# A change to a kernel

A Trainium2 kernel in raw Bass. Each change is traced through the code before it is run; then its result is given, and at the end why.

## The inputs

From the reference program:

~~~python
kernel_name = 'mk_perceiver_d2_seqx_r2_3db88a'
~~~

The reference program's inputs, by name, type and shape:

~~~text
x: float32 [4, 128, 512]
ctx_1024: float32 [4, 2048, 512]
mask_BxSxS2_bk1: bool [4, 128, 2048]
L0_xattn_Wq: float32 [512, 512]
L0_xattn_bq: float32 [512]
L0_xattn_Wk: float32 [512, 512]
L0_xattn_bk: float32 [512]
L0_xattn_Wv: float32 [512, 512]
L0_xattn_bv: float32 [512]
L0_xattn_scale: float32 [1, 1, 512]
L0_attn_Wq: float32 [512, 128]
L0_attn_bq: float32 [128]
L0_attn_Wk: float32 [512, 128]
L0_attn_bk: float32 [128]
L0_attn_Wv: float32 [512, 128]
L0_attn_bv: float32 [128]
L0_attn_Wg: float32 [512, 128]
L0_attn_bg: float32 [128]
L0_attn_Wo: float32 [128, 512]
L0_attn_bo: float32 [512]
L0_ffn_w1: float32 [512, 2048]
L0_ffn_b1: float32 [2048]
L0_ffn_w2: float32 [2048, 512]
L0_ffn_b2: float32 [512]
L1_xattn_Wq: float32 [512, 512]
L1_xattn_Wk: float32 [512, 512]
L1_xattn_Wv: float32 [512, 512]
L1_xattn_Wo: float32 [512, 512]
L1_attn_wq: float32 [1024, 512]
L1_attn_wk: float32 [1024, 512]
L1_attn_wv: float32 [1024, 512]
L1_attn_wo: float32 [512, 1024]
L1_ffn_gate_w: float32 [8, 512]
L1_ffn_w1: float32 [8, 512, 1408]
L1_ffn_w2: float32 [8, 1408, 512]
L1_ffn_w3: float32 [8, 512, 1408]
~~~

## The kernel

This version passes the check below. Parts that the changes do not touch are left out, as marked.

~~~python
from contextlib import ExitStack
import numpy as np
import concourse.bass as bass
from concourse import mybir
ALU = mybir.AluOpType
ACT = mybir.ActivationFunctionType
AX = mybir.AxisListType
F32 = mybir.dt.float32
F32R = mybir.dt.float32r
I32 = mybir.dt.int32
BF16 = mybir.dt.bfloat16
U8 = mybir.dt.uint8
# ... lines 13 to 15 left out
class Plan:
    def __init__(self, nc, ctx):
# ... lines 18 to 21 left out
        self.count = {}
        self.seen = {}
    def sem(self, name):
        if name not in self.sems:
            self.sems[name] = self.ctx.enter_context(self.nc.semaphore("s_" + name))
            self.count[name] = 0
    def tick(self, name, ins, by=1):
        self.sem(name)
        ins.then_inc(self.sems[name], by)
        self.count[name] += by
        return (name, self.count[name])
    def need(self, eng, *toks):
        for t in toks:
            if t is None:
                continue
            if isinstance(t, list):
                self.need(eng, *t)
                continue
            if self.seen.get((eng, t[0]), 0) < t[1]:
                self.eng[eng].wait_ge(self.sems[t[0]], t[1])
                self.seen[(eng, t[0])] = t[1]
    def dma(self, eng, name, dst, src):
        return self.tick(name, self.eng[eng].dma_start(dst, src), 16)
def build(nc, I, out, D, stop=99):
    ctx = ExitStack()
    with ctx:
        ctx.enter_context(nc.allow_low_precision(reason="f32r halves of a float32 split"))
        P = Plan(nc, ctx)
        need, tick, dma = P.need, P.tick, P.dma
        pe, act, dve, pool = nc.tensor, nc.scalar, nc.vector, nc.gpsimd
        base = (nc.sbuf_base + 127) // 128 * 128
        low = [base]
        def keep(name, shape, dt=F32):
            n = int(np.prod(shape[1:])) * (2 if dt == BF16 else 4)
            t = nc.alloc_sbuf_tensor_at(name, shape, dt, offset=low[0])
            low[0] += (n + 63) // 64 * 64
            return t
        class Region:
            def __init__(self, at):
                self.at = at
            def __call__(self, name, shape, dt=F32):
                n = int(np.prod(shape[1:])) * (2 if dt == BF16 else 4)
                t = nc.alloc_sbuf_tensor_at(name, shape, dt, offset=self.at)
                self.at += (n + 63) // 64 * 64
                assert self.at <= nc.sbuf_usable_end, (name, self.at)
                return t
        bank = [ctx.enter_context(nc.psum_tensor(f"bank{i}", [128, 512], F32)) for i in range(8)]
        free = [None] * 8
        def f(ap):
            return ap.bitcast(F32)
# ... lines 72 to 74 left out
            pe.matmul(o, ah, bl, start=False, stop=False, skip_group_check=skip)
            return pe.matmul(o, al, bh, start=False, stop=stop, skip_group_check=skip)
        X = keep("X", [128, 4, 512])
        yt_at = low[0]
        YT = keep("YT", [128, 4, 512])
# ... lines 80 to 86 stand in the diff
        BNS = keep("BNS", [128, 4, 6])
        MV = keep("MV", [128, 4, 2])
        yn_at = low[0]
        YN = keep("YN", [128, 2, 512])
        fixed = low[0]
        x_tok = [None] * 4
        yt_readers = []
        st = {"yn": [None, None]}
        def norm_rate(b):
            need("dve", x_tok[b])
            t = tick("dve", dve.bn_stats(BNS[:, b, :], X[:, b, :]))
# ... lines 98 to 100 left out
            t = tick("dve", dve.tensor_scalar(SM[:, b:b + 1], MV[:, b, 1:2], 1e-5, None, ALU.add))
            need("act", t)
            return tick("act", act.activation(SM[:, 4 + b:5 + b], SM[:, b:b + 1], ACT.Sqrt))
        def norm_rows(b, t):
            need("dve", t)
            t = tick("dve", dve.reciprocal(SM[:, 8 + b:9 + b], SM[:, 4 + b:5 + b]))
            need("dve", t, st["yn"][b % 2])
            return tick("dve", dve.tensor_scalar(YN[:, b % 2, :], X[:, b, :], MV[:, b, 0:1], SM[:, 8 + b:9 + b],
                                                 ALU.subtract, ALU.mult))
        def norm_turn(b, t, bk, high=None):
            need("pe", t, t_c, free[bk])
            for c in range(4):
                m = pe.transpose(bank[bk][:, 128 * c:128 * c + 128], YN[:, b % 2, 128 * c:128 * c + 128], IDN[:])
            t = tick("pe", m)
            st["yn"][b % 2] = t
            need("act", t, *yt_readers)
            cs, o = slice(128 * b, 128 * b + 128), bank[bk][:].rearrange("p (c t) -> p c t", c=4)
            t = tick("act", act.copy((YT if high is None else high)[:, :, cs], o))
            if high is not None:
                need("dve", t, *yt_readers)
                t = tick("dve", dve.tensor_tensor(YTL[:, :, cs], o, f(high[:, :, cs]), ALU.subtract))
            free[bk] = t
            return t
        def layernorm(b, bk=None):
            return norm_turn(b, norm_rows(b, norm_rate(b)), b % 2 if bk is None else bk)
        def layernorm_all(bg, high=None):
# ... lines 127 to 130 left out
            for b in range(4):
                t_y.append(norm_turn(b, t_n[b], b % 2, high))
# ... lines 133 to 142 left out
        BV = R("BV", [128, 512])
# ... lines 144 to 157 left out
        FA = R("FA", [128, NF + 1, 512])
        FB = R("FB", [128, NF + 1, 512])
        FH = R("FH", [128, NF, 512], F32R)
        FL = R("FL", [128, NF, 512], F32R)
# ... lines 162 to 169 left out
        RR = R("RR", [128, 72])
# ... lines 171 to 197 left out
        x_tok = [dma("sp", "ldx", X[:], I["x"])] * 4
# ... lines 199 to 208 left out
        for dst, k in ((GWT, "gw"), (GWO, "gwo"), (GBO, "gbo"), (GBV, "gbv"), (GB, "gb"), (GMI, "gm")):
# ... lines 210 to 359 left out
        def scale_tile(F):
            i, s = F.i, F.i % NF
            need("act", F.t_r, *fh_free[s])
            t_hi = tick("act", act.activation(FH[:, s], FA[:, s], ACT.Copy, scale=RR[:, i:i + 1]))
            need("dve", t_hi, *fh_free[s])
            t_lo = tick("dve", dve.scalar_tensor_tensor(out=FL[:, s], in0=FA[:, s], scalar=RR[:, i:i + 1],
# ... lines 366 to 393 left out
        def finish_l0(b, t_kv):
# ... lines 395 to 420 left out
            t_o = tick("pe", m)
            need("dve", t_kb, *st["yn"])
            t = tick("dve", dve.tensor_tensor(YN[:, 0, :], QF[:, b, :], bank[3][:], ALU.mult))
            free[3] = t
            need("dve", t)
            t = tick("dve", dve.tensor_reduce(QK[:, 0, :], YN[:, 0, :].rearrange("p (h d) -> p h d", h=16),
                                              AX.X, ALU.add))
            need("dve", t)
            t = tick("dve", dve.tensor_scalar(QK[:, 1, :], QK[:, 0, :], 1e-6, None, ALU.add))
            need("dve", t)
            t = tick("dve", dve.reciprocal(QK[:, 1, :], QK[:, 1, :]))
            need("dve", t)
            t = tick("dve", dve.tensor_tensor(QK[:, 2, :], QK[:, 1, :], QK[:, 0, :], ALU.mult))
            yield
            need("dve", t, t_o)
            h16 = lambda ap: ap.rearrange("p (h d) -> p h d", h=16)
            t = tick("dve", dve.tensor_tensor(h16(YN[:, 0, :]), h16(bank[2][:]),
                                              QK[:, 1, :].unsqueeze(2).broadcast_to([128, 16, 32]), ALU.mult))
            free[2] = t
            t2 = tick("dve", dve.tensor_tensor(h16(YN[:, 1, :]), h16(BV[:]),
                                               QK[:, 2, :].unsqueeze(2).broadcast_to([128, 16, 32]), ALU.mult))
            yield
            need("dve", t, t2)
            t = tick("dve", dve.tensor_tensor(X[:, b, :], X[:, b, :], YN[:, 0, :], ALU.add))
            need("dve", t)
            t = tick("dve", dve.tensor_tensor(X[:, b, :], X[:, b, :], YN[:, 1, :], ALU.add))
            x_tok[b] = t
            st["yn"] = [t, t]
            if stop > 1:
                t = norm_rate(b)
                if b < 3:
                    yield
                t = norm_rows(b, t)
                yield
                t_yt[b] = norm_turn(b, t, 2)
        t_yt = [None] * 4
        def so_far():
            return [(n, P.count[n]) for n in ("pe", "act", "dve", "pool")]
# ... lines 459 to 466 left out
        B1.at += 512
        EKH = B1("EKH", [128, 2, 512], F32R)
        EKL = B1("EKL", [128, 2, 512], F32R)
# ... lines 470 to 473 left out
        FF = Region(B1.at)
        W1 = FF("W1", [128, 4, 2048])
        W2 = FF("W2", [128, 16, 512])
        HT = FF("HT", [128, 512])
        HTH = FF("HTH", [128, 2, 512], F32R)
        B1C = FF("B1C", [128, 16])
        B2R = FF("B2R", [128, 512])
# ... lines 481 to 487 stand in the diff
        def split_weights(dst, src, t):
            need("act", t)
            need("dve", t)
            t = tick("act", act.copy(dst[:, 0], src))
            need("dve", t)
            return tick("dve", dve.tensor_tensor(dst[:, 1], src, f(dst[:, 0]), ALU.subtract))
# ... lines 494 to 498 left out
        def bg_split(g):
            s = g % 2
            need("act", bgs["ld"], bgs["free"][s])
            t = tick("act", act.copy(BCH[:, s], BCT[:]))
            need("dve", t)
            bgs["split"] = bgt[g] = tick("dve", dve.tensor_tensor(BCL[:, s], BCT[:], f(BCH[:, s]), ALU.subtract))
        def kv_batch(b):
            for g in range(8 * b, 8 * b + 8):
# ... lines 507 to 511 left out
                for c in range(2):
# ... lines 513 to 515 left out
                    for half in range(2):
                        cs = slice(256 * c + 128 * half, 256 * c + 128 * half + 128)
                        for k in range(4):
                            m = mm3(bank[bk][:, 256 * half:256 * half + 256], (WKT[:, 0, k, cs], WKT[:, 1, k, cs]),
                                    (BCH[:, s, k], BCL[:, s, k]), k == 0, k == 3)
                        if half == 0:
                            yield
                    t = tick("pe", m)
                    need("act", t, bgs["kw"][e])
                    t = tick("act", act.copy(EKH[:, e], bank[bk][:]))
                    need("dve", t, bgs["kw"][e])
                    t2 = tick("dve", dve.tensor_tensor(EKL[:, e], bank[bk][:], f(EKH[:, e]), ALU.subtract))
# ... lines 528 to 535 stand in the diff
                for r in range(2):
                    u = bgs["u"] = bgs["u"] + 1
                    bk = bgs["bank"] + u % 2
                    need("pe", bgs["wv"], free[bk])
                    for k in range(4):
                        cs = slice(128 * r, 128 * r + 128)
                        m = mm3(bank[bk][:], (BCH[:, s, k, cs], BCL[:, s, k, cs]),
                                (WVT[:, 0, k], WVT[:, 1, k]), k == 0, k == 3)
                        if k == 1:
                            yield
# ... lines 546 to 553 left out
                    t = tick("act", act.copy(EV[:, :, r, :, 0, :], hv))
# ... lines 555 to 557 left out
                    if r == 1:
                        need("sp", t)
                        cols = slice(256 * (g % 8), 256 * (g % 8) + 256)
                        bgs["vw"] = dma("sp", "vw", VD[b, :, :, cols].rearrange("g p c -> p g c"),
                                        f(EV[:]).rearrange("p g r h x d -> p g (r h x d)"))
                    yield
            kv_done[b] = [bgs["kw"][0], bgs["kw"][1], bgs["vw"]]
        bgen = [None]
        def bg(n=1):
            for _ in range(n):
                if bgen[0] is not None and next(bgen[0], "end") == "end":
                    bgen[0] = None
        def bg_rest():
            while bgen[0] is not None:
# ... lines 572 to 574 left out
        for i in range(64 + 3):
            if i < 16 and i % 4 == 0:
                side.append(q_side(i // 4))
# ... lines 578 to 589 left out
            if 0 <= i - 3 < 64:
                t_kv = kvtile(F[i - 3])
                if (i - 3) % 16 == 15:
                    side.append(finish_l0((i - 3) // 16, t_kv))
            for x in list(side):
                if next(x, "end") == "end":
# ... lines 596 to 610 left out
        for _ in side.pop():
# ... lines 612 to 629 left out
        for j, bk in enumerate((0, 1, 4)):
# ... lines 631 to 643 left out
        free[1] = t_k
        need("act", t_p[2])
        t_g = tick("act", act.activation(GT0[:], bank[4][:], ACT.Sigmoid, bias=GB[:, 2:3]))
        free[4] = t_g
        need("dve", t_p[0])
        t_qq = tick("dve", dve.tensor_scalar(GQ[:], bank[0][:], GB[:, 0:1], None, ALU.add))
        free[0] = t_qq
# ... lines 651 to 655 left out
        free[5] = t_v
# ... lines 657 to 661 left out
        for lev in range(-1, 7):
# ... lines 663 to 673 left out
            if 0 <= lev < 6:
                sz = 1 << lev
                n = 512 // sz // 2
                src, dst = tt[lev % 2], tt[(lev + 1) % 2]
# ... lines 678 to 694 left out
        free[0] = t
# ... lines 696 to 705 left out
        WT = Region(g_at)
        WO1 = WT("WO1", [128, 8, 512])
# ... lines 708 to 730 left out
        def split_w1(j):
            if j < 16:
                src = W1[:, :, 128 * j:128 * j + 128]
# ... lines 734 to 737 left out
        def split_w2(j):
            need("act", w2s_free[j % 2])
            t = tick("act", act.copy(W2S[:, j % 2, 0], W2[:, j]))
# ... lines 741 to 744 left out
        for j in range(17):
            split_w1(j + 1)
            if j < 16:
# ... lines 748 to 755 left out
                t = tick("act", act.copy(HTH[:, s], HT[:]))
                need("dve", t)
                t_h[j] = tick("dve", dve.tensor_tensor(HTL[:, s], HT[:], f(HTH[:, s]), ALU.subtract))
                if j == 15:
                    yt_readers[:] = [w1s_free[s]]
# ... lines 761 to 763 left out
            if j >= 1:
# ... lines 765 to 767 left out
                for b in range(4):
                    bs = slice(128 * b, 128 * b + 128)
# ... lines 770 to 772 left out
        for b in range(4):
            need("dve", t_y, x_tok[b])
            t = tick("dve", dve.tensor_tensor(X[:, b, :], X[:, b, :], bank[4 + b][:], ALU.add))
            free[4 + b] = t
            need("dve", t)
            x_tok[b] = tick("dve", dve.tensor_tensor(X[:, b, :], X[:, b, :], B2R[:], ALU.add))
        if finish_at(3):
            return
        A = Region(B1.at)
        QS = A("QS", [128, 16, 128], F32R)
        NK = 3
        KST = A("KST", [128, 2, 2048], F32R)
        VG = A("VG", [128, 2, 16, 128], F32R)
        at_t = A.at
        TT = A("TT", [128, 4, 2048])
        al = Region(at_t)
        QH = al("QH", [128, 4, 512], F32R)
        QL = al("QL", [128, 4, 512], F32R)
        NP = 4
        PTH = A("PTH", [128, NP, 512], F32R)
        PTL = A("PTL", [128, NP, 512], F32R)
        assert A.at <= g_at
        A = Region(wq_at)
        MASK = A("MASK", [128, 2, 2048], BF16)
# ... lines 797 to 805 stand in the diff
        KSA = Region(yn_at)("KSA", [128, 1024], F32R)
        KSB = A("KSB", [128, 1024], F32R)
        KEYS = [[KST[:, j, 0:1024], KST[:, j, 1024:2048]] for j in range(2)] + [[KSA[:], KSB[:]]]
        SC1 = float(np.float32(1.0) / np.sqrt(np.float32(32.0)))
        fg = so_far()
# ... lines 811 to 815 left out
        for c in range(4):
            bk = c % 2
            need("pe", free[bk])
            for k in range(4):
                m = pe.matmul(bank[bk][:], WQ1[:, k, 128 * c:128 * c + 128], YT[:, k, :],
                              start=(k == 0), stop=(k == 3))
            t = tick("pe", m)
            need("act", t)
            t1 = tick("act", act.copy(QH[:, c], bank[bk][:]))
            need("dve", t1)
            t2 = free[bk] = tick("dve", dve.tensor_tensor(QL[:, c], bank[bk][:], f(QH[:, c]), ALU.subtract))
            bg(1)
# ... lines 828 to 840 stand in the diff
        vg_free = [None, None]
        t_vl = {}
        tt_free = [[t_qd] * 4 for _ in range(4)]
        pt_free = [None] * 4
        sb_n = 0
        tb_n = 0
        mask_free = [None, None]
        mu_free = None
        t_mk = {}
        t_qs = {}
# ... lines 851 to 859 stand in the diff
                while kv_done[b] is None:
                    bg()
                need("sp", vg_free[g % 2], *kv_done[b])
                t_vl[g] = dma("sp", f"ldv{g % 2}", f(VG[:, g % 2]),
                              VD[b, h // 2].rearrange("p (k d) -> p k d", k=16))
        def load_head(n):
            if n >= 64:
                return
            b, h = n // 16, n % 16
            if h == 0:
                while kv_done[b] is None:
                    bg()
# ... lines 872 to 892 stand in the diff
            nonlocal sb_n
            n, kc = g // 4, g % 4
# ... lines 895 to 901 stand in the diff
            need("pe", free[bk])
            keys = KEYS[ks][kc // 2][0:96, 512 * (kc % 2):512 * (kc % 2) + 512]
            t = tick("pe", pe.matmul(bank[bk][:], QS[0:96, h, :], keys, start=True, stop=True))
            need("dve", t)
            t2 = free[bk] = tick("dve", dve.tensor_tensor_reduce(
                TT[:, sl, 512 * kc:512 * kc + 512], bank[bk][:], MASK[:, b % 2, 512 * kc:512 * kc + 512],
                1.0, NEG, ALU.add, ALU.max, MX[:, n % 4, kc:kc + 1]))
            if kc < 3:
                return
            k_free[ks] = t
# ... lines 912 to 916 left out
            if h == 15:
                mask_free[b % 2] = t2
                if b < 2:
                    load_mask(b + 2)
            need("dve", t2)
            t = tick("dve", dve.tensor_reduce(MX[:, n % 4, 4:5], MX[:, n % 4, 0:4], AX.X, ALU.max))
            need("dve", t)
            t = tick("dve", dve.tensor_scalar(MX[:, n % 4, 5:6], MX[:, n % 4, 4:5], -SC1, None, ALU.mult))
            t_m[n] = t
        def exp_chunk(g):
            n, kc = g // 4, g % 4
            if n >= 64:
                return
            b, h, sl, cs = n // 16, n % 16, n % 4, slice(512 * kc, 512 * kc + 512)
# ... lines 931 to 938 stand in the diff
            p, pc = g // 8, g % 8
            bk, q = 5 + tb_n % 2, g % NP
            tb_n += 1
            need("pe", t_e[(2 * p, pc // 2)], t_e[(2 * p + 1, pc // 2)], t_c, free[bk])
            for j in range(4):
                kt, n = 2 * pc + j // 2, 2 * p + j % 2
                m = pe.transpose(bank[bk][:, 128 * j:128 * j + 128], TT[:, n % 4, 128 * kt:128 * kt + 128], IDN[:])
            t = tick("pe", m)
            if pc % 2:
                tt_free[2 * p % 4][pc // 2] = tt_free[(2 * p + 1) % 4][pc // 2] = t
            need("act", t, pt_free[q])
            t = tick("act", act.copy(PTH[:, q], bank[bk][:]))
# ... lines 951 to 953 left out
        def value_piece(g):
            p, pc, q = g // 8, g % 8, g % NP
            hp = p % 8
            if pc == 0:
# ... lines 958 to 963 stand in the diff
                js = slice(256 * j, 256 * j + 256)
                pe.matmul(bank[vb][:, 0:256], v, PTH[:, q, js], start=(kt == 0), stop=False)
                m = pe.matmul(bank[vb][:, 0:256], v, PTL[:, q, js], start=False, stop=(kt == 15))
            t = pt_free[q] = tick("pe", m)
            if pc < 7:
# ... lines 969 to 1034 stand in the diff
        RC = R("RC", [128, 2, 64])
        CM = R("CM", [128, 128])
        assert R.at <= B1.at
        next_loads = [(WA[:, w, k], I["wqkv"][:, w, k]) for w in range(3) for k in range(4)]
        next_loads += [(WO2[:, 2 * j:2 * j + 2], I["wo2"][:, 2 * j:2 * j + 2]) for j in range(4)]
# ... lines 1040 to 1048 left out
        bgen[0] = (x for b in range(1, 4) for x in kv_batch(b))
# ... lines 1050 to 1052 left out
            if g >= 4:
                exp_chunk(g - 4)
            if g in (4, 8):
                load_vg(g // 4 - 1)
            bg(1)
# ... lines 1058 to 1068 stand in the diff
            if g % 8 != 2:
                bg(1)
            if g < 42 and g % 3 == 0:
                bg(1)
# ... lines 1073 to 1082 stand in the diff
        QR = R("QR", [128, 2, 1024])
        KR = R("KR", [128, 2, 1024])
        VV = R("VV", [128, 2, 1024])
        QT2 = R("QT2", [128, 8, 128])
        KT2 = R("KT2", [128, 8, 128])
# ... lines 1088 to 1094 left out
        assert R.at <= io_at
        TP = Region(io_at)
        IO = TP("IO", [128, 128])
        SLOT = TP("SLOT", [128, 4])
        TRI = TP("TRI", [128, 128])
        GAT = TP("GAT", [128, 4, 8])
        TIE = TP("TIE", [128, 8, 8])
        SCO = TP("SCO", [128, 4, 8])
# ... lines 1103 to 1108 left out
        EW = [TP(f"EW{j}", [128, 2048]) for j in range(2)]
        over = Region(fixed)
        EW += [over(f"EW{j}", [128, 2048]) for j in range(2, 10)]
        NE = len(EW)
        GTILES = [4] * 8 + [3]
        GWIDTH = [512] * 4 + [384] * 2 + [512] * 3
        GAT0 = [sum(t * w for t, w in zip(GTILES[:g], GWIDTH)) for g in range(9)]
        t_ew = {}
        def load_group(q, *toks):
            if q < 72:
                e, g = divmod(q, 9)
# ... lines 1120 to 1126 stand in the diff
        t_yt = [None] * 4
        need("pe", t_wb)
        need("dve", t_wb)
        pr_n = 0
        rt_free = [None, None]
# ... lines 1132 to 1135 left out
        def project(b, w):
# ... lines 1137 to 1139 left out
            for n in range(2):
# ... lines 1141 to 1143 left out
                for k in range(4):
                    m = pe.matmul(bank[bk][:], YT[:, k, 128 * b:128 * b + 128], WA[:, w, k, 512 * n:512 * n + 512],
                                  start=(k == 0), stop=(k == 3))
                t = tick("pe", m)
                if w == 2:
                    need("dve", t, vv_free[s])
                    t_vv[b] = free[bk] = tick("dve", dve.tensor_copy(VV[:, s, 512 * n:512 * n + 512], bank[bk][:]))
                    yt_readers[:] = [t]
                    yield
# ... lines 1153 to 1157 left out
                tick("dve", dve.tensor_tensor(ta, ps, RC[:, 0].unsqueeze(1).broadcast_to([128, 8, 64]), ALU.mult))
                tick("dve", dve.tensor_tensor(tb[:, :, 0:32], ps[:, :, 32:64],
                                              RC[:, 1, 0:32].unsqueeze(1).broadcast_to([128, 8, 32]), ALU.mult))
                t = free[bk] = tick("dve", dve.tensor_tensor(tb[:, :, 32:64], ps[:, :, 0:32],
                                                             RC[:, 1, 32:64].unsqueeze(1).broadcast_to([128, 8, 32]),
                                                             ALU.mult))
                dst, fr, tk = ((QR, qr_free, t_qr), (KR, kr_free, t_kr))[w]
                need("pool", t, fr[s])
                t = tick("pool", pool.tensor_tensor(dst[:, s, 512 * n:512 * n + 512], RT[:, pr_n % 2, 0],
                                                    RT[:, pr_n % 2, 1], ALU.add))
                rt_free[pr_n % 2] = tk[b] = t
                yt_readers[:] = [("pe", P.count["pe"])]
                yield
        tr_n = 0
        def turn(dst, src, blocks, t_src, t_dst_free, engs):
# ... lines 1173 to 1175 left out
            for j0 in range(0, blocks, 4):
# ... lines 1177 to 1179 left out
                for j in range(4):
                    m = pe.transpose(bank[bk][:, 128 * j:128 * j + 128], src(j0 + j), IDN[:])
# ... lines 1182 to 1184 left out
                t = free[bk] = tick(e, (dve.tensor_copy if e == "dve" else act.copy)(dst(j0), bank[bk][:].rearrange("p (a b) -> p a b", a=4)))
# ... lines 1186 to 1188 left out
        def route(b):
# ... lines 1190 to 1220 left out
            own = SCO[:, b, :].unsqueeze(2).broadcast_to([128, 8, 8])
# ... lines 1222 to 1233 left out
        def attend(b, fill):
# ... lines 1235 to 1271 left out
            t_rs = tick("dve", dve.reciprocal(M2[:, 3, :], M2[:, 2, :]))
# ... lines 1273 to 1288 left out
            to, _ = turn(lambda j: OT2[:, j:j + 4, :], lambda j: O2[:, 128 * j:128 * j + 128], 8, t, t_wo, ["act"])
# ... lines 1290 to 1335 left out
        WS = R("WS", [128, NR, 2, 1024], F32R)
# ... lines 1337 to 1371 left out
        free[3] = t
# ... lines 1373 to 1385 left out
        E = P.eng
        count = {eng: {} for eng in ("pe", "act", "dve", "sp")}
# ... lines 1388 to 1391 left out
        def when(eng, e, body, settle=()):
# ... lines 1393 to 1399 left out
            if settle:
                with E[eng].Else():
                    for n in settle:
                        E[eng].drain().then_inc(P.sems[n], owed.pop(n))
# ... lines 1404 to 1407 left out
        def half(i):
# ... lines 1409 to 1412 left out
        def split_half(i):
            if i >= 8 * 18:
                return
            q, w, at, n = half(i)
            s = i % NR
            src = EW[q % NE][:, at:at + n * w]
            need("act", t_ew[q], ws_free[s])
            t_hi = tick("act", act.copy(WS[:, s, 0, 0:n * w], src))
            low = "pool" if i % 6 == 5 else "dve"
            need(low, t_hi)
            t_lo = tick(low, E[low].tensor_tensor(WS[:, s, 1, 0:n * w], src, f(WS[:, s, 0, 0:n * w]), ALU.subtract))
# ... lines 1424 to 1427 left out
        def times_half(i, o, a, start, stop):
            q, w, at, n = half(i)
# ... lines 1430 to 1478 left out
        def turn_pe(v, bk, sem):
# ... lines 1480 to 1482 left out
            T[v]["hs"] = T[v]["xwt"] = tick(sem, m)
# ... lines 1484 to 1510 left out
        def gate(v, n, bk):
# ... lines 1512 to 1679 left out
        own = {"xsp0": "sp", "xsp1": "sp", "xpe": "pe", "xact": "act", "xdve": "dve"}
# ... lines 1681 to 1683 left out
        def mark(eng, by=1, name=None):
            name = name or "x" + eng
            P.sem(name)
            P.count[name] += by
            todo[eng][-1][3] = (P.sems[name], by)
            return (name, P.count[name])
        def wait(eng, *toks):
            for t in toks:
                if t is not None and P.seen.get((eng, t[0]), 0) < t[1]:
                    todo[eng].append([E[eng].wait_ge, (P.sems[t[0]], t[1]), {}, None])
                    P.seen[(eng, t[0])] = t[1]
        def far_block(e, kb):
# ... lines 1696 to 1726 left out
            for g in range(9):
# ... lines 1728 to 1733 left out
                for h, n in ((0, 2), (1, nt - 2)):
                    src = EW[s][:, 2 * h * w:(2 * h + n) * w]
# ... lines 1736 to 1783 left out
            for eng in engines:
                wait(eng, *[(o, P.count[o]) for o in own])
        fin = [(k, P.count[k]) for k in ("pe", "act", "dve", "pool", "pe1", "peg", "pes", "act1", "dve1")]
        blocks = {}
        for e in range(8):
            for kb in (2, 3):
                todo = {eng: [] for eng in engines}
                before, seen = {o: P.count.get(o, 0) for o in own}, dict(P.seen)
                far_block(e, kb)
                P.seen = seen
                blocks[e, kb] = todo, {o: P.count[o] - before[o] for o in own}
        for eng in engines:
            need(eng, *fin)
            load_count(eng, 8)
            with E[eng].If(count[eng][8] > 256):
                for e in range(8):
                    load_count(eng, e)
                    for kb in (2, 3):
                        todo, by = blocks[e, kb]
                        with E[eng].If(count[eng][e] > 128 * kb):
                            for fn, args, kw, inc in todo[eng]:
                                ins = fn(*args, **kw)
                                if inc is not None:
                                    ins.then_inc(*inc)
                        with E[eng].Else():
                            for o in own:
                                if own[o] == eng:
                                    E[eng].drain().then_inc(P.sems[o], by[o])
                        E[eng].end_ifs()
            E[eng].end_ifs()
        for i in range(4):
            x_tok[i] = tick("dve", dve.tensor_tensor(X[:, i, :], X[:, i, :], bank[4 + i][:], ALU.add))
        finish_at(stop)
def layouts(inputs):
    a = {k: np.asarray(v) for k, v in inputs.items()}
    kp = lambda w: np.ascontiguousarray(w.reshape(-1, 128, w.shape[-1]).transpose(1, 0, 2))
    rep = lambda v: np.ascontiguousarray(np.broadcast_to(v.reshape(1, -1), (128, v.size)))
    ar = {}
    ar["x"] = np.ascontiguousarray(a["x"].transpose(1, 0, 2))
    c = a["ctx_1024"].reshape(32, 2, 128, 4, 128)
    ar["ctxN"] = np.ascontiguousarray(c.reshape(32, 2, 128, 512).transpose(0, 2, 1, 3))
    ar["ctxT"] = np.ascontiguousarray(c.transpose(0, 4, 3, 1, 2).reshape(32, 128, 4, 256))
# ... lines 1826 to 1829 left out
    ar["idn"] = np.eye(128, dtype=np.float32)
    ar["ones"] = np.ones((128, 128), np.float32)
    r01 = np.zeros((128, 2), np.float32)
    r01[0, 0] = r01[1, 1] = 1
    ar["r01"] = r01
    sel2 = np.zeros((128, 128), np.float32)
    sel2[:2] = 1
    ar["sel2"] = sel2
    i = np.arange(128)
    ar["blk"] = (i[:, None] // 32 == i[None, :] // 32).astype(np.float32)
    ar["gw"] = np.ascontiguousarray(np.stack([kp(a["L0_attn_W" + n]) for n in "qkgv"], 1))
    ar["gwo"] = a["L0_attn_Wo"]
    ar["gbo"], ar["gbv"] = rep(a["L0_attn_bo"]), rep(a["L0_attn_bv"])
    ar["gb"] = np.ascontiguousarray(np.stack([a["L0_attn_b" + n] for n in "qkgv"], 1))
    gm = np.zeros((128, 8, 128), np.uint8)
    gm[:, 0] = np.eye(128)
    for lev in range(7):
        z = i >> lev
        gm[:, lev + 1] = (z[:, None] % 2 == 0) & (z[None, :] == z[:, None] + 1)
    ar["gm"] = gm.view(np.int32)
# ... lines 1850 to 1860 stand in the diff
    ar["mask"] = np.ascontiguousarray(a["mask_BxSxS2_bk1"]).view(np.int32)
    ar["wqkv"] = np.ascontiguousarray(np.stack([kp(a["L1_attn_w" + n].T) for n in "qkv"], 1))
    ar["wo2"] = kp(a["L1_attn_wo"].T)
    freqs = np.outer(np.arange(128, dtype=np.float32),
                     np.float32(1.0) / np.float32(10000.0) ** (np.arange(0, 64, 2, dtype=np.float32) / np.float32(64)))
    co, si = np.cos(freqs).astype(np.float32), np.sin(freqs).astype(np.float32)
    ar["rope"] = np.ascontiguousarray(np.stack([np.concatenate([co, co], 1), np.concatenate([-si, si], 1)], 1))
    ar["causal"] = np.where(i[:, None] >= i[None, :], 0.0, MASKED).astype(np.float32)
    ar["iota"] = np.ascontiguousarray(np.broadcast_to(np.arange(128, dtype=np.float32), (128, 128)))
    ar["slot"] = (i[:, None] + 128 * np.arange(4)[None, :]).astype(np.float32)
    ar["tri"] = (i[:, None] < i[None, :]).astype(np.float32)
    ar["gate"] = kp(a["L1_ffn_gate_w"].T)
    j = np.arange(8)
    ar["tie"] = np.ascontiguousarray(np.broadcast_to((j[None, :] < j[:, None]).astype(np.float32), (128, 8, 8)))
    sele = np.zeros((128, 8, 128), np.float32)
# ... lines 1876 to 1880 left out
    groups += [w2[:, :, 4 * c:4 * c + 4] for c in range(3)]
    ar["ewg"] = np.ascontiguousarray(np.concatenate([g.reshape(8, 128, -1) for g in groups], 2))
    return ar
def program(nc, ar, stop=99):
    I = {k: nc.dram_tensor("in_" + k, v.shape, mybir.dt.from_np(v.dtype), kind="ExternalInput").ap()
# ... lines 1886 to 1893 stand in the diff
    from concourse.bass_utils import run_bass_kernel_spmd as _run
    ar = layouts(inputs)
    nc = _bacc.Bacc("TRN2", target_bir_lowering=False, num_devices=1)
    program(nc, ar)
    r = _run(nc, [{"in_" + k: v for k, v in ar.items()}], core_ids=[0])
    return r.results[0]["out"].transpose(1, 0, 2).copy()
~~~

## The check

Each version is built for the chip and then run in the instruction-level simulator with its race detector on. The run must end, and the outputs must be finite and agree with the reference within bounds. A version can fail by a data race, a semaphore race, a deadlock, NaN or inf, wrong values, a read of memory that it has not written, or a refusal by the build. The simulator fills memory that was never written with NaN and refuses most reads of bytes that still belong to an earlier tile.

## Change 1, to the kernel above

~~~diff
--- before.py
+++ after.py
@@ -80,7 +80,6 @@
         YTL = nc.alloc_sbuf_tensor_at("YTL", [128, 4, 512], F32R, offset=yt_at)
         IDN = keep("IDN", [128, 128])
         ONES = keep("ONES", [128, 128])
-        sel2_at = low[0]
         SEL2 = keep("SEL2", [128, 128], F32R)
         R01 = keep("R01", [128, 2])
         SM = keep("SM", [128, 64])
@@ -481,7 +480,7 @@
         W1S = FF("W1S", [128, 2, 2, 4, 128], F32R)
         W2S = FF("W2S", [128, 2, 2, 512], F32R)
         assert FF.at <= g_at, (FF.at, g_at)
-        KDH, KDL, VD = D["kh"], D["kl"], D["v"]
+        KD, VD = D["k"], D["v"]
         bgs = {"ld": None, "split": None, "free": [None, None], "ek": [None, None], "ev": [None, None],
                "u": 0, "bank": 0, "kw": [None, None], "vw": None}
         kv_done = [None] * 4
@@ -528,8 +527,8 @@
                     free[bk] = t2
                     need("sp", t2)
                     rows, cols = slice(256 * c, 256 * c + 256), slice(256 * (g % 8), 256 * (g % 8) + 256)
-                    for dst, src in ((KDH, EKH), (KDL, EKL)):
-                        t = dma("sp", f"kw{e}", dst[b, rows, cols].rearrange("(a p) t -> p a t", a=2),
+                    for x, src in enumerate((EKH, EKL, EKH)):
+                        t = dma("sp", f"kw{e}", KD[b, rows, x, cols].rearrange("(a p) t -> p a t", a=2),
                                 f(src[:, e]).rearrange("p (a t) -> p a t", a=2))
                     bgs["kw"][e] = t
                     yield
@@ -797,9 +796,8 @@
         MUI = YT[:, 3, :].bitcast(I32)
         MU = YT[:, 3, :].bitcast(U8)
         OTS = YT[:, 0:2, :].rearrange("p a (c q) -> p (a c) q", c=4)
-        R2 = YT[0:16, 2, :].rearrange("p (a q) -> p a q", a=4)
-        PAR = nc.alloc_sbuf_tensor_at("PAR", [128, 128], F32, offset=sel2_at)
-        OWN = SM[0:16, 16:24]
+        LR = YT[:, 2, 0:256].rearrange("p (a q) -> p a q", a=2)
+        DG = YT[:, 2, 256:512].rearrange("p (a q) -> p a q", a=2)
         MX = A("MX", [128, 4, 8])
         SUM = A("SUM", [128, 2, 16, 4])
         RS = A("RS", [128, 16])
@@ -828,13 +826,10 @@
         yt_readers[:] = [t]
         t_wq1 = t
         need("sp", t2, t_wq1)
-        dma("sp", "ldlr", PAR[:], I["par"])
-        t_lr = dma("sp", "ldlr", OWN, I["own"])
-        for src, dst in ((QH, D["qh"]), (QL, D["ql"])):
-            t_qd = dma("sp", "qd", dst.rearrange("(c p) t -> p c t", p=128), f(src[:]))
+        t_lr = dma("sp", "ldlr", LR, I["lr"])
+        for x, src in enumerate((QH, QH, QL)):
+            t_qd = dma("sp", "qd", D["q"].rearrange("(c p x) t -> x p c t", p=128, x=3)[x], f(src[:]))
         bg_rest()
-        def q_dram(k, b):
-            return D[k].rearrange("(h r) t -> r h t", r=32)[:, :, 128 * b:128 * b + 128]
         qs_free = [None, None]
         k_free = [None, None, st["yn"]]
         t_kl = {}
@@ -851,9 +846,8 @@
         def load_qs(b, half):
             hs = slice(8 * half, 8 * half + 8)
             need("sp", t_qd, qs_free[half])
-            dma("sp", f"ldqs{half}", f(QS[0:32, hs]), q_dram("qh", b)[:, hs])
-            dma("sp", f"ldqs{half}", f(QS[32:64, hs]), q_dram("qh", b)[:, hs])
-            t_qs[(b, half)] = dma("sp", f"ldqs{half}", f(QS[64:96, hs]), q_dram("ql", b)[:, hs])
+            t_qs[(b, half)] = dma("sp", f"ldqs{half}", f(QS[0:96, hs]),
+                                  D["q"].rearrange("(h p) t -> p h t", p=96)[:, hs, 128 * b:128 * b + 128])
         def load_vg(g):
             if g < 32:
                 b, h = g // 8, 2 * (g % 8)
@@ -872,21 +866,16 @@
                 need("sp", *kv_done[b])
             sl = n % NK
             need("sp", k_free[sl])
-            rows = slice(32 * h, 32 * h + 32)
-            halves = [(KEYS[sl][j], slice(1024 * j, 1024 * j + 1024)) for j in range(2)]
-            if sl < 2:
-                halves = [(KST[:, sl], slice(0, 2048))]
-            for dst, cs in halves:
-                t_hi = dma("sp", f"ldkh{sl}", f(dst[0:32]), KDH[b, rows, cs])
-            for dst, cs in halves:
-                t_lo = dma("sp", f"ldkl{sl}", f(dst[32:64]), KDL[b, rows, cs])
-            need("pool", t_hi, k_free[sl], ("pool", P.count["pool"]))
-            t_kl[n] = [[tick("pool", pool.tensor_copy(dst[64:96], f(dst[0:32]))), t_lo] for dst in KEYS[sl]]
+            rows = KD[b].rearrange("(h d) x t -> h (d x) t", h=16)[h]
+            halves = [(KST[0:96, sl % 2], slice(0, 2048))]
+            if sl == 2:
+                halves = [(KSA[0:96], slice(0, 1024)), (KSB[0:96], slice(1024, 2048))]
+            t_kl[n] = [dma("sp", f"ldk{sl}{j}", f(dst), rows[:, cs]) for j, (dst, cs) in enumerate(halves)]
         def load_mask(b):
             nonlocal mu_free
             need("sp", mu_free)
             t = dma("sp", "ldm", MUI, I["mask"][b])
-            need("pool", t, mask_free[b % 2], ("pool", P.count["pool"]))
+            need("pool", t, mask_free[b % 2])
             mu_free = t_mk[b] = tick("pool", pool.tensor_scalar(MASK[:, b % 2], MU, MASKED, None, ALU.mult))
         t_e, t_m = {}, {}
         def score_chunk(g):
@@ -895,7 +884,7 @@
             if n >= 64:
                 return
             b, h, sl, ks = n // 16, n % 16, n % 4, n % NK
-            need("pe", t_kl[n][kc // 2], t_qs[(b, h // 8)])
+            need("pe", t_kl[n][-1 if kc > 1 else 0], t_qs[(b, h // 8)])
             need("dve", t_mk[b], tt_free[sl][kc])
             bk = (0, 1, 4)[sb_n % 3]
             sb_n += 1
@@ -931,8 +920,7 @@
             need("act", t_m[n])
             t_e[(n, kc)] = tick("act", act.activation(TT[:, sl, cs], TT[:, sl, cs], ACT.Exp, bias=MX[:, n % 4, 5:6],
                                                       scale=SC1, accum_out=SUM[:, b % 2, h, kc:kc + 1]))
-        t_ots = [None]
-        ots_free = [None]
+        ots_free = [None] * 8
         t_ev = {}
         def turn_piece(g):
             nonlocal tb_n
@@ -958,6 +946,11 @@
                 vbank[0] = 7 if bgen[0] is not None or p % 2 else 3
             vb = vbank[0]
             need("pe", t_ev[g], free[vb], t_vl[p])
+            if pc == 0:
+                need("pe", t_dg[0], t_lr)
+                for h in range(2):
+                    m = pe.matmul(bank[vb][:, 256:384], LR[:, h, :], DG[:, h, :], start=(h == 0), stop=(h == 1))
+                dg_free[0] = tick("pe", m)
             for j in range(2):
                 kt = 2 * pc + j
                 v = VG[:, p % 2, kt, :]
@@ -969,66 +962,55 @@
                 return
             vg_free[p % 2] = t
             load_vg(p + 2)
-            need("act", t, ots_free[0])
-            need("dve", t, ots_free[0])
-            t1 = tick("act", act.copy(OTS[0:64, hp, :], bank[vb][0:64, 0:128]))
-            t2 = tick("dve", dve.tensor_copy(OTS[64:128, hp, :], bank[vb][64:128, 128:256]))
-            free[vb] = t_ots[0] = [t1, t2]
-            if hp == 7:
-                closing.append(close_batch(p // 8))
-        closing = []
-        vbank = [7]
-        def close_batch(b):
+            need("act", t, ots_free[hp])
+            t = tick("act", act.copy(OTS[:, hp, :], bank[vb][:, 256:384]))
+            need("dve", t)
+            for h in range(2):
+                r = slice(64 * h, 64 * h + 64)
+                t = tick("dve", dve.tensor_tensor(OTS[r, hp, :], bank[vb][r, 128 * h:128 * h + 128],
+                                                  OTS[r, hp, :], ALU.mult))
+            free[vb] = t
+            waiting.append((p // 8, hp, t, g))
+        t_dg = [None]
+        dg_free = [None]
+        def pair_sums(p):
+            b, c = p // 8, 2 * (p % 8)
+            need("dve", t_e[(2 * p, 3)], t_e[(2 * p + 1, 3)])
+            t = tick("dve", dve.tensor_reduce(RS[:, c:c + 2], SUM[:, b % 2, c:c + 2, :], AX.X, ALU.add))
+            need("dve", t)
+            t = tick("dve", dve.reciprocal(RS[:, c:c + 2], RS[:, c:c + 2]))
+            need("dve", t, dg_free[0])
+            t_dg[0] = tick("dve", dve.tensor_tensor(DG, IDN[:].unsqueeze(1).broadcast_to([128, 2, 128]),
+                                                    RS[:, c:c + 2].unsqueeze(2).broadcast_to([128, 2, 128]), ALU.mult))
+        waiting = []
+        wo_bank = [None]
+        def project_out(g):
             nonlocal tb_n
-            yield
-            need("dve", t_e[(16 * b + 15, 3)])
-            t_rs = tick("dve", dve.tensor_reduce(RS[:], SUM[:, b % 2], AX.X, ALU.add))
-            need("dve", t_rs)
-            t_rs = tick("dve", dve.reciprocal(RS[:], RS[:]))
-            need("dve", t_rs)
-            bk = 5 + tb_n % 2
-            tb_n += 1
-            need("pe", t_rs, free[bk])
-            t = tick("pe", pe.transpose(bank[bk][0:16, 0:128], RS[:], IDN[:]))
-            yield
-            need("dve", t, ots_free[0])
-            t_rst = free[bk] = tick("dve", dve.tensor_copy(ONES[0:16, :], bank[bk][0:16, 0:128]))
-            t_o = []
-            t = None
-            for half in range(2):
-                need("dve", t_rst, t, t_lr)
-                t = tick("dve", dve.tensor_tensor(R2, ONES[0:16, :].unsqueeze(1).broadcast_to([16, 4, 128]),
-                                                  OWN[:, 4 * half:4 * half + 4].unsqueeze(2).broadcast_to([16, 4, 128]),
-                                                  ALU.mult))
-                if bgen[0] is None:
-                    bk = 2
-                else:
-                    bk = 5 + tb_n % 2
-                    tb_n += 1
-                need("pe", t, t_lr, free[bk])
-                t = tick("pe", pe.matmul(bank[bk][:].rearrange("p (a q) -> p a q", a=4), PAR[0:16, :], R2,
-                                         start=True, stop=True))
-                yield
-                need("dve", t, t_ots[0])
-                og = OTS[:, 4 * half:4 * half + 4, :]
-                free[bk] = tick("dve", dve.tensor_tensor(og, og, bank[bk][:].rearrange("p (a q) -> p a q", a=4),
-                                                         ALU.mult))
-                t_o.append(free[bk])
-            yield
-            spread = bgen[0] is None
-            if spread:
-                bk = 2
-            else:
+            if not waiting:
+                return
+            b, c, t, at = waiting[0]
+            if c == 0 and bgen[0] is None:
+                wo_bank[0] = 2
+            if wo_bank[0] is None:
+                if len(waiting) < 8:
+                    return
                 bk = 5 + tb_n % 2
                 tb_n += 1
-            need("pe", *t_o, free[bk])
-            for c in range(8):
-                m = pe.matmul(bank[bk][:], OTS[:, c, :], WO1[:, c, :], start=(c == 0), stop=(c == 7))
-                if spread and c % 3 == 2:
-                    yield
-            t = ots_free[0] = tick("pe", m)
-            need("dve", t)
-            x_tok[b] = free[bk] = tick("dve", dve.tensor_tensor(X[:, b, :], X[:, b, :], bank[bk][:], ALU.add))
+                pairs = [waiting.pop(0) for _ in range(8)]
+            else:
+                if at > g - 2:
+                    return
+                bk = wo_bank[0]
+                pairs = [waiting.pop(0)]
+            need("pe", free[bk] if pairs[0][1] == 0 else None)
+            for b, c, t, at in pairs:
+                need("pe", t)
+                t = tick("pe", pe.matmul(bank[bk][:], OTS[:, c, :], WO1[:, c, :], start=(c == 0), stop=(c == 7)))
+                ots_free[c] = t
+            if c == 7:
+                need("dve", t)
+                x_tok[b] = free[bk] = tick("dve", dve.tensor_tensor(X[:, b, :], X[:, b, :], bank[bk][:], ALU.add))
+        vbank = [7]
         R = Region(fixed)
         WA = R("WA", [128, 3, 4, 1024])
         WO2 = R("WO2", [128, 8, 512])
@@ -1058,11 +1040,12 @@
         for g in range(256 + 2):
             if g < 256:
                 turn_piece(g)
+                if g % 8 == 0:
+                    pair_sums(g // 8)
                 score_chunk(g + 12)
                 exp_chunk(g + 8)
             if g >= 2:
-                if closing and next(closing[0], "end") == "end":
-                    closing.pop()
+                project_out(g - 2)
                 if g % 8 == 2:
                     bg(1)
                 value_piece(g - 2)
@@ -1073,10 +1056,10 @@
             if bgen[0] is None and g % 4 == 0 and next_loads:
                 need("sp", *bgs["free"], *kv_done[3])
                 t_wb = dma("sp", "ldb", *next_loads.pop(0))
-        for _ in closing.pop():
-            pass
+        while waiting:
+            project_out(300)
         assert not next_loads
-        yt_readers[:] = [ots_free[0], t_mk[3]]
+        yt_readers[:] = [*ots_free, t_mk[3]]
         if finish_at(4):
             return
         RT = R("RT", [128, 2, 2, 512])
@@ -1120,7 +1103,7 @@
                 n = GTILES[g] * GWIDTH[g]
                 need("sp", *toks)
                 t_ew[q] = dma("sp", f"ldew{q % NE}", EW[q % NE][:, 0:n], I["ewg"][e][:, GAT0[g]:GAT0[g] + n])
-        for dst, k in ((IO, "iota"), (SLOT, "slot"), (TRI, "tri"), (GAT, "gate"), (TIE, "tie"), (ONES, "ones")):
+        for dst, k in ((IO, "iota"), (SLOT, "slot"), (TRI, "tri"), (GAT, "gate"), (TIE, "tie")):
             t_ec = dma("sp", "ldec", dst[:], I[k])
         for q in range(2):
             load_group(q)
@@ -1850,11 +1833,9 @@
     ar["L1k"], ar["L1v"], ar["L1q"] = (kp(a["L1_xattn_W" + n].T) for n in "kvq")
     wo = a["L1_xattn_Wo"].T.reshape(8, 2, 1, 32, 512)
     ar["L1o"] = kp(np.broadcast_to(wo, (8, 2, 2, 32, 512)).reshape(1024, 512))
-    h16 = np.arange(16)
-    par = np.zeros((128, 128), np.float32)
-    par[:16] = h16[:, None] % 2 == i[None, :] // 64
-    ar["par"] = par
-    ar["own"] = (h16[:, None] // 2 == np.arange(8)[None, :]).astype(np.float32)
+    lr = np.zeros((128, 2, 128), np.float32)
+    lr[:, 0, :64] = lr[:, 1, 64:] = 1
+    ar["lr"] = lr
     ar["w1"], ar["w2"] = kp(a["L0_ffn_w1"]), kp(a["L0_ffn_w2"])
     ar["b1"] = np.ascontiguousarray(a["L0_ffn_b1"].reshape(16, 128).T)
     ar["b2"] = rep(a["L0_ffn_b2"])
@@ -1886,8 +1867,8 @@
          for k, v in ar.items()}
     out = nc.dram_tensor("out", [128, 4, 512], F32, kind="ExternalOutput").ap()
     D = {k: nc.dram_tensor("tmp_" + k, s, F32, kind="Internal").ap()
-         for k, s in (("kh", [4, 512, 2048]), ("kl", [4, 512, 2048]), ("v", [4, 8, 128, 2048]),
-                      ("qh", [512, 512]), ("ql", [512, 512]))}
+         for k, s in (("k", [4, 512, 3, 2048]), ("v", [4, 8, 128, 2048]),
+                      ("q", [1536, 512]))}
     build(nc, I, out, D, stop)
 def kernel(**inputs):
     import concourse.bacc as _bacc
~~~

### Trace

1. Hunks in order.
 - `sel2_at` goes.
 - `KD` [4,512,3,2048] replaces the two K temporaries. `kv_batch` issues three stores per chunk on `kw{e}`.
 - `LR` and `DG` take `YT[:, 2]`. `PAR`, `OWN` and `R2` go.
 - `D["q"]` [1536,512] gets three stores on `qd`, and `load_qs` becomes one load.
 - `load_head` uses `ldk{sl}{j}` with no pool copy, and `load_mask` loses a pool self-wait.
 - `score_chunk` indexes `t_kl` differently.
 - `value_piece` adds two matmuls into `bank[vb][:, 256:384]`. Evacuation is rewritten.
 - `pair_sums` and `project_out` replace `close_batch`.
 - The `ones` reload goes, and `lr` replaces `par` and `own` in the layouts.

2. Do the Q and K row orders match? K stores go to `KD[b, rows, x, cols]` with x = 0,1,2 for EKH, EKL, EKH. The load `"(h d) x t -> h (d x) t"` puts element (d,x) on partition 3d+x; its strides 6144 and 2048 merge. Q stores with `"(c p x) t -> x p c t"` write row 3(128c+p)+x for QH, QH, QL. The load with p=96 takes row 96h+3d+x. Head 5, d=7, x=1 gives 502, and 3(32·5+7)+1 = 502. The products are QH·KH, QH·KL and QL·KH, the same three terms as before. The orders agree.

3. Are the three stores per semaphore waited on in full? `bgs["kw"][e] = t` is the third token, 48 per use, and `act` and `dve` both wait on it before rewriting EKH/EKL. `kv_done` holds both `kw` tokens and precedes each K load. `t_qd` is 48, and both `load_qs` and `tt_free` wait on it. The Trainium skill says that only a full DMA count means landed data; each wait is the full running total.

4. K slots. For n=0, slot 0, the destination `KST[0:96, 0]` takes all 2048 columns, a one-token list, so index 0 and -1 are the same. For n=2, slot 2, KSA and KSB have separate tokens: kc 0,1 use the first, kc 2,3 the last. n=63 has slot 0 again. Every load after a slot's first waits on `k_free[sl]`, the PE tick of kc=3 of the preceding head in that slot. Shapes are 96×2048 or 96×1024 on both sides. No partition above 95 is read, because `keys` is 0:96.

5. Does the mask lose an order it needs? The pool op waits on its mask DMA and on `mask_free[b % 2]`. MU is reused only after `mu_free`. The first mask DMA is issued on SP after `need("sp", t2, t_wq1)`, so PE reads of the old weights in that area are behind it. Batches 0 and 1 write different slots, and 2 and 3 wait on the DVE readers. The pool copies that made the self-wait relevant are gone. This order holds.

6. First bytes of LR and DG. `LR` is loaded on SP after `t_wq1`, the last YT reader, with [128,2,128] on both sides. PE waits on `t_lr`. DG is first written by DVE, whose QL subtraction followed an ACT copy that waited on that same last PE tick. DG occupies columns 256:512 and LR 0:256; OTS is in planes 0,1 and MU in plane 3, so there is no overlap. DVE now reads `IDN`. PE waited on `t_c` before its transposes, and DVE has since consumed PE and ACT results, so the load is behind it.

7. `pair_sums(p)` at g=8p asks for `t_e[(2p+1, 3)]`, chunk 8p+7. The preceding iteration emitted `exp_chunk(8p-1+8)`, exactly that chunk. For p=31 it is chunk 255, emitted at g=247. At p=0 chunks 0..7 must come from the prologue, whose lines are partly left out, though exp at g+8 implies them. Does DVE wait on something behind itself? That exp needs `t_m[2p+1]`, created in `score_chunk(8p+7)` five iterations earlier, so no cycle forms. DG for pair p+1 is written at g=8p+8 and waits on `dg_free`, set at outer g=8p+2.

8. The matmul pair: out[m,q] = sum over k of LR[k,h,m]·DG[k,h,q]. Rows below 64 get the reciprocal of head 2p at q, the others that of head 2p+1. All 128 rows of columns 256:384 are written. Afterwards the value group starts in the same bank. Does its `start` destroy the factors? The Trainium skill's PSUM page says `first_mm` clears bits, not data, and the factor group is finished by then. So the data stay readable. `need("pe", t_ev[g], free[vb], ...)` stands before the factor matmuls.

9. Evacuation. ACT waits on the last PE tick and `ots_free[hp]`, then copies the factors to `OTS[:, hp]`. DVE waits on ACT, then multiplies rows 0:64 with bank columns 0:128, and rows 64:128 with columns 128:256. Each op has one PSUM input and one SBUF input on the same partitions, in place. `free[vb]` is the second DVE tick, which also lies after ACT's read, so no two engines share the bank.

10. `project_out`. While `bgen` is alive, `waiting` grows to 8 and all pairs go into bank 5 or 6 after `free[bk]`. With batch 0, the eighth entry is added by `value_piece(63)` at outer g=65, and the projection is issued at g=66. Pair 8 evacuates OTS[0] at outer g=73, so `ots_free[0]` is current. Once `bgen` ends, `wo_bank` becomes 2 only with c==0 at the front; any backlog drains one per iteration with start at c=0 and stop at c=7. Bank 2's group stays open while scores use 0,1,4, transposes 5,6 and values 3,7, so none clears its bits. Background bank assignment lines are left out, but bank 2 is taken only after the generator ends, behind `free[2]`.

11. The tail. At g=257 the last pair is appended with at=255. `project_out(300)` then drains it. `yt_readers` holds all eight PE tokens; the last follows the final factor matmuls and all reads of OTS, so the next YT writes are ordered.

12. Does the removed ONES reload leave bad data? Its only printed overwriter, the copy into `ONES[0:16, :]`, is removed too. The original load is in left-out lines; `ar["ones"]` remains. SEL2 is likewise no longer overwritten. Nothing printed shows a fault here.

13. Weighing: layouts agree, each slot has a wait, and no cycle appeared. The riskiest new access is the factor area sharing `bank[vb]` with the value group; it is closed by `need("pe", t_ev[g], free[vb], t_vl[p])` and by the start flag clearing bits only. The unseen initial ONES load is the residual doubt. The forecast is a pass.

Verdict before the run: it passes the check (chance of passing: 86 in 100).

### Result

The version passed the check. It also gave the right result on a Trainium2 chip.

## Why change 1 passed

A near version failed with a data race:

~~~text
PsumBankConflict: PSUM bank conflict (core 0): Activation READ(bank7) and the earlier PE WRITE(bank7) both use PSUM bank 7, partitions 0-31, and nothing orders them: the earlier instruction is PE instruction #3137 and engine Activation is only synchronized with PE instructions through #3132.
Prior Instruction I-6849 :  PE Matmult out=[dt.float32@bank7_set:[[512, 128], [1, 256]]] in=[dt.float32r@PTL_5628_set+256:[[2048, 128], [1, 256]], dt.float32r@VG_5623_set+1152:[[4096, 128], [1, 128]]] start_tensor_calc=False stop_tensor_calc=False tile_size=(128, 128) tile_position=(0, 0)  update:S[s_pe]++1
[cut]
~~~

From that version to this one:

~~~diff
--- before.py
+++ after.py
@@ -959,12 +959,11 @@
                 m = pe.matmul(bank[vb][:, 0:256], v, PTL[:, q, js], start=False, stop=(kt == 15))
             t = pt_free[q] = tick("pe", m)
-            if pc == 4:
-                need("act", dg_free[0], ots_free[hp])
-                t_sums[0] = tick("act", act.copy(OTS[:, hp, :], bank[vb][:, 256:384]))
             if pc < 7:
                 return
             vg_free[p % 2] = t
             load_vg(p + 2)
-            need("dve", t, t_sums[0])
+            need("act", t, ots_free[hp])
+            t = tick("act", act.copy(OTS[:, hp, :], bank[vb][:, 256:384]))
+            need("dve", t)
             for h in range(2):
                 r = slice(64 * h, 64 * h + 64)
@@ -975,5 +974,4 @@
         t_dg = [None]
         dg_free = [None]
-        t_sums = [None]
         def pair_sums(p):
             b, c = p // 8, 2 * (p % 8)
~~~

The easiest place to break is the evacuation of `bank[vb]`. It holds the factors in columns 256:384 and the value sums in columns 0:256. The factors are ready early, but PE keeps writing the bank until `pc` is 7.

This version copies the factors only after the `pc < 7` return, behind `need("act", t, ots_free[hp])`, where `t` is the tick of the piece's last value matmul. The DVE multiplies wait on that copy, and `free[vb] = t` carries the last multiply's tick, so PE, ACT and DVE take turns.

The near version copied at `pc == 4` behind `need("act", dg_free[0], ots_free[hp])`. That covers the factor matmuls but not the value matmuls after them. Its message fits: the PE write covers 256 columns from the bank's start, reads `VG` at +1152, which is 9 × 128, so slot 0 and `kt` 9, and increments `s_pe`. That is the closing matmul of piece 4, #3137, while ACT was synchronized only through #3132.

The columns are disjoint, yet the message flags the bank. The PSUM page gives the same rule: two engines in one bank and quadrant must be ordered, whichever columns they touch.

The factors survive the value group's `start=(kt == 0)`, because on that page `first_mm` clears bits, not data.

The trace in hindsight. Step 9 decided it: ACT waits on the last PE tick, DVE on ACT, and the bank is freed last. Step 8 gave the other half, that the factors outlive the start flag.

The "five iterations earlier" of step 7 holds counted from `pair_sums` at g=8p. Counted from the exp at g=8p-1, `score_chunk(8p+7)` at g=8p-5 is four iterations earlier, and the order is the same.

Recounted and in agreement: row 502, 48 per `kw` use, chunk 255 at g=247, and the batch 0 projection at g=66 before the `OTS[0]` rewrite at 73.

Steps 7, 10 and 12 touch left-out lines: the prologue, the background banks and the first `ONES` load. The pass settles these for the checker, and the right result on the chip agrees. Step 13 named the PE wait on `free[vb]` as the closing line. The near run shows that the ACT wait on `t` matters as well.

To carry over. When a change parks a finished result in a PSUM bank that another accumulation still writes, check that the reader on another engine waits for the last matmul into that bank before its read, not merely for the one that made its columns.
